# A change to a kernel

A Trainium2 kernel in raw Bass. Each change is traced through the code before it is run; then its result is given, and at the end why.

## The inputs

From the reference program:

~~~python
kernel_name = 'mk_macaron_d1_jaxref_r8_06abbe'
_drawn_inputs = setup_inputs
def setup_inputs(seed: int=0):
    np.random.seed(seed)
    _w = jnp.asarray
    def _L0_attn_setup():
        import jax, jax.numpy as jnp
        import numpy as np
        EMBED = 128
        HEADS = 16
        key = jax.random.key(seed)
        ks = jax.random.split(key, 6)
        N, S = (1, 512)
        half = EMBED // 2
        x = jax.random.normal(ks[0], (N, S, EMBED), dtype=jnp.float32)
        Wq = jax.random.normal(ks[1], (half, half), dtype=jnp.float32) * 0.02
        Wk = jax.random.normal(ks[2], (half, half), dtype=jnp.float32) * 0.02
        Wv = jax.random.normal(ks[3], (half, half), dtype=jnp.float32) * 0.02
        Wo = jax.random.normal(ks[4], (EMBED, half), dtype=jnp.float32) * 0.02
        bo = jnp.zeros((EMBED,), dtype=jnp.float32)
        return {'x': x, 'Wq': Wq, 'Wk': Wk, 'Wv': Wv, 'Wo': Wo, 'bo': bo}
    _L0_attn_in = _L0_attn_setup()
    def _L0_ffn_setup():
        import jax, jax.numpy as jnp
        import numpy as np
        E, TOP_K, D, H = (8, 2, 128, 256)
        B, S = (2, 256)
        key = jax.random.key(seed)
        ks = jax.random.split(key, 10)
        s = 0.02
        return {'x': jax.random.normal(ks[0], (B, S, D), dtype=jnp.float32), 'gate_w': jax.random.normal(ks[1], (E, D), dtype=jnp.float32) * s, 'gate_b': jnp.zeros((E,), dtype=jnp.float32), 'w0': jax.random.normal(ks[2], (E, H, D), dtype=jnp.float32) * s, 'b0': jnp.zeros((E, H), dtype=jnp.float32), 'w1': jax.random.normal(ks[3], (E, H, D), dtype=jnp.float32) * s, 'b1': jnp.zeros((E, H), dtype=jnp.float32), 'w2': jax.random.normal(ks[4], (E, D, H), dtype=jnp.float32) * s, 'b2': jnp.zeros((E, D), dtype=jnp.float32)}
    _L0_ffn_in = _L0_ffn_setup()
    _d = {'L0_attn_x': _L0_attn_in['x'], 'L0_attn_Wq': _L0_attn_in['Wq'], 'L0_attn_Wk': _L0_attn_in['Wk'], 'L0_attn_Wv': _L0_attn_in['Wv'], 'L0_attn_Wo': _L0_attn_in['Wo'], 'L0_attn_bo': _L0_attn_in['bo'], 'L0_ffn_gate_w': _L0_ffn_in['gate_w'], 'L0_ffn_gate_b': _L0_ffn_in['gate_b'], 'L0_ffn_w0': _L0_ffn_in['w0'], 'L0_ffn_b0': _L0_ffn_in['b0'], 'L0_ffn_w1': _L0_ffn_in['w1'], 'L0_ffn_b1': _L0_ffn_in['b1'], 'L0_ffn_w2': _L0_ffn_in['w2'], 'L0_ffn_b2': _L0_ffn_in['b2']}
    _x0 = _d['L0_attn_x']
    _d['L0_attn_x'] = jax.random.normal(jax.random.fold_in(jax.random.key(seed), 1), (16, 256, 128), dtype=_x0.dtype)
    del _x0
    return _d
def setup_inputs(seed=0):
    import zlib
    import numpy as np
    out = dict(_drawn_inputs(seed))
    spreads = {'L0_attn_bo': (0.0, 0.1),
     'L0_ffn_gate_b': (0.0, 0.1),
     'L0_ffn_b0': (0.0, 0.8),
     'L0_ffn_b1': (0.0, 0.8),
     'L0_ffn_b2': (0.0, 0.1)}
    factors = {'L0_attn_Wq': 8.0,
     'L0_attn_Wk': 8.0,
     'L0_attn_Wv': 8.0,
     'L0_attn_Wo': 8.0,
     'L0_ffn_w0': 8.0,
     'L0_ffn_w1': 8.0,
     'L0_ffn_w2': 7.903}
    for name, (base, spread) in spreads.items():
        noise = np.random.default_rng([zlib.crc32(name.encode()), seed]).standard_normal(out[name].shape)
        drawn = base * np.exp(spread * noise) if base else spread * noise
        out[name] = jnp.asarray(drawn.astype(out[name].dtype))
    for name, factor in factors.items():
        out[name] = (out[name] * factor).astype(out[name].dtype)
    return out
~~~

## The kernel

This version passes the check below. Parts that the changes do not touch are left out, as marked.

~~~python
from contextlib import ExitStack
import concourse.bass as bass
from concourse import mybir
ALU = mybir.AluOpType
ACT = mybir.ActivationFunctionType
AX = mybir.AxisListType
F32 = mybir.dt.float32
F32R = mybir.dt.float32r
BF16 = mybir.dt.bfloat16
U32 = mybir.dt.uint32
I32 = mybir.dt.int32
P = 128
NB, S = 16, 256
TOKENS = NB * S
TILES = TOKENS // P
E, HID = 8, 256
CH = HID // P
UNITS = E * CH
T = 512
TG = T // P
GROUPS = TOKENS // T
NH, DH, HALF = 16, 4, 64
EPS = 1e-5
SLOTS = 256
REGION = TOKENS + SLOTS
LISTED = (2 * TOKENS + E * (SLOTS - 1)) // SLOTS
SPARE = LISTED - 2 * TOKENS // SLOTS
ROWS = E * REGION + SPARE * SLOTS
LIMITS = TOKENS // SLOTS
W1H, W1L, W0H, W0L, W2H, W2L = (i * HID for i in range(6))
WCOLS = 6 * HID
# ... lines 32 to 34 left out
DUMP = LISTED * SLOTS
def wait(eng, sem, value):
    if value > 0:
        eng.wait_ge(sem, value)
def macaron(nc, x, gate_wT, gate_b, w0T, b0T, w1T, b1T, w2T, b2, wqT, wkT, wvT, woT, bo, out):
    x_dram = x.rearrange("b (p j) d -> p b j d", j=2)
    out_dram = out.rearrange("b (p j) d -> p b j d", j=2)
    kq_dram = nc.dram_tensor("kq_pieces", [NB, 4, 2, HALF, S], BF16)
    x_rows = nc.dram_tensor("x_rows", [ROWS, XCOLS], F32)
    y_rows = nc.dram_tensor("y_rows", [LISTED * SLOTS, P], F32)
    y_tokens = nc.dram_tensor("y_tokens", [2 * TOKENS + DUMP, P], F32)
    with ExitStack() as ctx:
        def sb(name, shape, dt=F32):
            return ctx.enter_context(nc.sbuf_tensor(name, shape, dt))
# ... lines 49 to 51 left out
        before = sb("before", [P, P], BF16)
        ones = sb("ones", [P, P], BF16)
        w_table = sb("w_table", [P, E, WCOLS], F32R)
# ... lines 55 to 65 left out
        ps = ctx.enter_context(nc.psum_tensor("ps", [P, 8, T], F32))
# ... lines 67 to 69 left out
        route = router(nc, ctx, xs, const, ps, x_rows)
        blocks = experts(nc, ctx, route, const, w_table, b_table, ps, x_rows, y_rows, y_tokens)
        attn = attention(nc, ctx, xs, ident, identb, wqk_hi, wqk_lo, wv_hi, wv_lo, wo_hi, wo_lo, bo_sb,
                         neg_half, kq_dram, ps, route, blocks, y_rows)
        first_ffn(nc, ctx, xs, x_dram, const, numbers_i, numbers, identb, w_table, b_table,
# ... lines 75 to 79 left out
def router(nc, c, xs, const, ps, x_rows):
    BANKS = ((6, 7), (2,))
    RX = 4
    def sb(n, shape, dt=F32):
        return c.enter_context(nc.sbuf_tensor(f"route_{n}", shape, dt))
    def sem(n):
        return c.enter_context(nc.semaphore(f"route_{n}"))
# ... lines 87 to 97 left out
    w12, rows = sb("w12", [P, 2, 2 * TILES]), sb("rows", [P, 2, 2 * TILES], U32)
# ... lines 99 to 116 left out
    list_step, list_ready = sem("list_step"), sem("list_ready")
# ... lines 118 to 159 left out
    def act_hi(act, g):
        act.wait_ge(xT_ready, g + 1)
        wait(act, logits_ready, g)
        nc.scalar.activation(x_hi[:], ps[:, bank(g), :], ACT.Copy).then_inc(xhi_done, 1)
# ... lines 164 to 197 left out
    def dve_weights(dve, g):
        dve.wait_ge(tanh_ready, g + 1)
        cols = slice(g * TG, (g + 1) * TG)
        nc.vector.tensor_scalar(w12[:, 0, cols], th[:], 0.25, 0.25, ALU.mult, ALU.add)
        nc.vector.tensor_scalar(w12[:, 1, cols], th[:], -0.25, 0.25, ALU.mult, ALU.add).then_inc(w12_done, 1)
# ... lines 203 to 222 left out
        o = ps[:, bank(g), 64:64 + TG * E]
        if g % GROUPS == GROUPS - 1:
            pe.wait_ge(run_ready, g + g // GROUPS + 2)
            pe.matmul(ps[:, bank(g), 96:96 + E], const["ones"][:], run[:, GROUPS % 2], start=True, stop=True)
        pe.matmul(o, const["before"][:], hot[:].rearrange("p t e -> p (t e)"), start=True, stop=False)
        for t in range(TG - 1):
            pe.matmul(o[:, (t + 1) * E:], const["ones"][:], hot[:, t].unsqueeze(1).broadcast_to([P, TG - 1 - t, E]),
                      start=False, stop=False)
        mm = pe.matmul(o, const["ones"][:], run[:, g % 2].unsqueeze(1).broadcast_to([P, TG, E]), start=False, stop=True)
        mm.then_inc(pos_ready, 1)
    def dve_positions(dve, g):
        dve.wait_ge(pos_ready, g + 1)
        o = ps[:, bank(g), 64:64 + TG * E].rearrange("p (t e) -> p t e", e=E)
        nc.vector.tensor_tensor(prod[:], pick[:, g % GROUPS], o.unsqueeze(1).broadcast_to([P, 2, TG, E]), ALU.mult).then_inc(prod_done, 1)
        dve.wait_ge(prod_done, g + 1)
        nc.vector.tensor_reduce(place[:], prod[:], AX.X, ALU.add).then_inc(place_done, 1)
        dve.wait_ge(place_done, g + 1)
        nc.vector.scalar_tensor_tensor(out=rows[:, :, g * TG:(g + 1) * TG], in0=top_f[:].rearrange("p t r -> p r t"),
                                       scalar=float(REGION), in1=place[:], op0=ALU.mult, op1=ALU.add).then_inc(rows_ready, 1)
    def pool_send(pool, g, ts=range(TG)):
        pool.wait_ge(rows_ready, g + 1)
        if g < RX:
            pool.wait_ge(marks_blank, 1)
        wait(pool, marked, 2 * (g - GROUPS + 1))
        for t in ts:
            for r in range(2):
                to = bass.IndirectOffsetOnAxis(ap=rows[:, r, g * TG + t:g * TG + t + 1], axis=0)
                nc.gpsimd.indirect_dma_start(out=x_rows[:, :], out_offset=to, in_=xn[:, g % RX, t, :],
                                             in_offset=None).then_inc(sent[g % RX], 16)
    def all_sent(eng, turn):
        for i in range(RX):
            eng.wait_ge(sent[i], 16 * 2 * TG * len(range(i, GROUPS * (turn + 1), RX)))
    def dve_list(dve, turn):
        last = GROUPS * (turn + 1) - 1
        dve.wait_ge(pos_ready, last + 1)
        total, done = ps[:, bank(last), 96:96 + E], 11 * turn
        nc.vector.tensor_tensor(tail_row[:, turn], total, const["base"], ALU.add).then_inc(list_ready, 1)
        nc.vector.tensor_tensor(over[:], total.unsqueeze(2).broadcast_to([P, E, LIMITS]),
                                const["limit"].unsqueeze(1).broadcast_to([P, E, LIMITS]), ALU.is_gt).then_inc(list_step, 1)
        dve.wait_ge(list_step, done + 1)
        nc.vector.tensor_reduce(blocks[:], over[:], AX.X, ALU.add).then_inc(list_step, 1)
        dve.wait_ge(list_step, done + 2)
        nc.vector.tensor_tensor(summed[:], blocks[:].unsqueeze(1).broadcast_to([P, E, E]),
                                const["upto"].rearrange("p (a b) -> p a b", b=E), ALU.mult).then_inc(list_step, 1)
        nc.vector.tensor_scalar(skip[:], blocks[:], -float(SLOTS), float(REGION), ALU.mult, ALU.add).then_inc(list_step, 1)
        dve.wait_ge(list_step, done + 4)
        nc.vector.tensor_reduce(ends[:], summed[:], AX.X, ALU.add).then_inc(list_step, 1)
        dve.wait_ge(list_step, done + 5)
        nc.vector.tensor_scalar(ended[:], ends[:], const["block"], None, ALU.is_le).then_inc(list_step, 1)
        dve.wait_ge(list_step, done + 6)
        nc.vector.tensor_tensor(skips[:], ended[:], skip[:], ALU.mult).then_inc(list_step, 1)
        nc.vector.tensor_reduce(expert[:], ended[:], AX.X, ALU.add).then_inc(list_step, 1)
        dve.wait_ge(list_step, done + 8)
        nc.vector.tensor_reduce(start[:], skips[:], AX.X, ALU.add).then_inc(list_step, 1)
        nc.vector.tensor_scalar(listed[:, turn, 1:2], expert[:], float(E - 1), None, ALU.min).then_inc(list_ready, 1)
        dve.wait_ge(list_step, done + 9)
        nc.vector.tensor_tensor(listed[:, turn, 0:1], start[:], const["first_row"], ALU.add).then_inc(list_ready, 1)
        nc.vector.scalar_tensor_tensor(out=closed[:], in0=ends[:], scalar=-float(SLOTS), in1=const["base"],
                                       op0=ALU.mult, op1=ALU.add).then_inc(list_step, 1)
        dve.wait_ge(list_step, done + 10)
        nc.vector.scalar_tensor_tensor(out=gap[:], in0=blocks[:], scalar=float(SLOTS), in1=closed[:],
                                       op0=ALU.mult, op1=ALU.add).then_inc(list_step, 1)
    def dve_find(dve, turn):
        dve.wait_ge(list_step, 11 * (turn + 1))
        nc.vector.tensor_tensor(gaps[:], pick[:].rearrange("p g r t e -> p (g r t) e"),
                                gap[:].unsqueeze(1).broadcast_to([P, GROUPS * 2 * TG, E]), ALU.mult).then_inc(find_step, 1)
        dve.wait_ge(find_step, 2 * turn + 1)
        nc.vector.tensor_reduce(moved[:], gaps[:], AX.X, ALU.add).then_inc(find_step, 1)
        dve.wait_ge(find_step, 2 * turn + 2)
        own = rows[:, :, turn * TILES:(turn + 1) * TILES].rearrange("p r (g t) -> p g r t", t=TG)
        nc.vector.tensor_tensor(y_at[:, turn], own, moved[:].rearrange("p (g r t) -> p g r t", r=2, t=TG),
                                ALU.subtract).then_inc(found, 1)
    def y_offset(turn, tile, r):
        g, t = divmod(tile, TG)
        return bass.IndirectOffsetOnAxis(ap=y_at[:, turn, g, r, t:t + 1], axis=0)
    return dict(begin=begin, blank=blank, pool_rstd=pool_rstd, dve_stats=dve_stats, dve_norm=dve_norm, pe_transpose=pe_transpose,
                act_hi=act_hi, dve_lo=dve_lo, pe_logits=pe_logits, dve_top=dve_top, act_tanh=act_tanh,
                dve_weights=dve_weights, dve_pick=dve_pick, pe_positions=pe_positions, dve_positions=dve_positions,
                pool_send=pool_send, dve_list=dve_list, dve_find=dve_find, found=found, y_offset=y_offset, all_sent=all_sent, list_ready=list_ready, listed=listed,
                tail_row=tail_row, w12=w12)
# ... lines 303 to 309 stand in the diff
        return c.enter_context(nc.semaphore(f"experts_{n}"))
# ... lines 311 to 317 stand in the diff
    hi_done, lo_done, y_ready, y_copied = sem("hi_done"), sem("lo_done"), sem("y_ready"), sem("y_copied")
    yT_ready, rows_done = sem("yT_ready"), sem("rows_done")
    m = {}
    def allocate(late, turn):
        def sb(n, shape, dt=F32):
            m[n] = late.enter_context(nc.sbuf_tensor(f"experts{turn}_{n}", shape, dt))
        sb("x", [P, XR, 2, XCOLS])
        sb("w", [P, WR, WCOLS], F32R)
        sb("b", [P, WR, BCOLS])
        sb("x_hi", [P, 2, SLOTS], F32R)
        sb("x_lo", [P, 2, SLOTS], F32R)
        sb("silu", [P, 2, CH, SLOTS])
        sb("act", [P, 2, CH, SLOTS])
        sb("act_hi", [P, AR, CH, SLOTS], F32R)
        sb("act_lo", [P, AR, CH, SLOTS], F32R)
        sb("y", [P, 2, SLOTS])
        sb("y_tokens", [P, YR, 2, P])
        if turn:
            sb("row", [P, 2, 2])
            m["to"] = late.enter_context(nc.sbuf_tensor("experts1_to", [P, IR, 2], U32))
    def steps(turn, before, after):
        own = range(turn * LISTED, (turn + 1) * LISTED)
        return range(own.start - before, own.stop + after), own
    def wait_out(eng, j):
        first = len(range(j % YR, LISTED, YR))
        uses = j // YR + 1
        wait(eng, y_out[j % YR], 16 * min(uses, first))
        wait(eng, y_sent[j % YR], 32 * (uses - first))
    def pe_x(pe, j):
        pe.wait_ge(x_in[j % XR], 16 * (j // XR + 1))
        wait(pe, xlo_done, j)
        for i in range(2):
            mm = pe.transpose(ps[:, XT, i * P:(i + 1) * P], m["x"][:, j % XR, i, 0:P], const["ident"][:])
# ... lines 351 to 359 stand in the diff
            wait(pe, free, CH * (j - 1))
            for k in range(CH):
                o = ps[:, bank, k * SLOTS:(k + 1) * SLOTS]
                pe.matmul(o, w[:, w_hi + k * P:w_hi + (k + 1) * P], hi, start=True, stop=False)
                pe.matmul(o, w[:, w_hi + k * P:w_hi + (k + 1) * P], lo, start=False, stop=False)
                mm = pe.matmul(o, w[:, w_lo + k * P:w_lo + (k + 1) * P], hi, start=False, stop=True)
            mm.then_inc(ready, 1)
    def pe_second(pe, j):
        pe.wait_ge(hi_done, j + 1)
        wait(pe, y_copied, j)
        w, o = m["w"][:, j % WR], ps[:, Y, 0:SLOTS]
        for k in range(CH):
            hi = m["act_hi"][:, j % AR, k]
            pe.matmul(o, w[:, W2H + k * P:W2H + (k + 1) * P], hi, start=(k == 0), stop=False)
            pe.matmul(o, w[:, W2L + k * P:W2L + (k + 1) * P], hi, start=False, stop=False)
        pe.wait_ge(lo_done, j + 1)
        for k in range(CH):
            mm = pe.matmul(o, w[:, W2H + k * P:W2H + (k + 1) * P], m["act_lo"][:, j % AR, k], start=False, stop=(k == CH - 1))
        mm.then_inc(y_ready, 1)
    def pe_rows(pe, j):
        pe.wait_ge(y_copied, j + 1)
        wait(pe, rows_done, j)
        for i in range(2):
            mm = pe.transpose(ps[:, YT, i * P:(i + 1) * P], m["y"][:, j % 2, i * P:(i + 1) * P], const["ident"][:])
        mm.then_inc(yT_ready, 1)
    def pe(pe, turn):
        js, own = steps(turn, AHEAD, ROW_LAG)
        for j in js:
            if j in own:
                pe_first(pe, j)
            if j + AHEAD in own:
                pe_x(pe, j + AHEAD)
            if j - Y_LAG in own:
                pe_second(pe, j - Y_LAG)
            if j - ROW_LAG in own:
                pe_rows(pe, j - ROW_LAG)
    def act_silu(act, j, k):
        act.wait_ge(h1_ready, j + 1)
        wait(act, act_done, CH * (j - 1))
        nc.scalar.activation(m["silu"][:, j % 2, k], ps[:, H1[j % 2], k * SLOTS:(k + 1) * SLOTS], ACT.Silu,
                             bias=m["b"][:, j % WR, B1 + k:B1 + k + 1]).then_inc(silu_done, 1)
    def act_xhi(act, j):
        act.wait_ge(xT_ready, j + 1)
        wait(act, h0_ready, j - 1)
        nc.scalar.activation(m["x_hi"][:, j % 2, :], ps[:, XT, 0:SLOTS], ACT.Copy).then_inc(xhi_done, 1)
    def act_hi(act, j):
        act.wait_ge(act_done, CH * (j + 1))
        wait(act, y_ready, j - AR + 1)
        nc.scalar.activation(m["act_hi"][:, j % AR].rearrange("p k t -> p (k t)"),
                             m["act"][:, j % 2].rearrange("p k t -> p (k t)"), ACT.Copy).then_inc(hi_done, 1)
    def act_y(act, j):
        act.wait_ge(y_ready, j + 1)
        wait(act, yT_ready, j - 1)
        nc.scalar.activation(m["y"][:, j % 2, :], ps[:, Y, 0:SLOTS], ACT.Identity,
# ... lines 414 to 428 stand in the diff
            if j + AHEAD in own:
                act_xhi(act, j + AHEAD)
            if j in own:
                act_hi(act, j)
            if j - Y_LAG in own:
                act_y(act, j - Y_LAG)
    def dve_act(dve, j, k):
        dve.wait_ge(h0_ready, j + 1)
        dve.wait_ge(silu_done, CH * j + k + 1)
        wait(dve, lo_done, j - 1)
        nc.vector.scalar_tensor_tensor(out=m["act"][:, j % 2, k], in0=ps[:, H0[j % 2], k * SLOTS:(k + 1) * SLOTS],
                                       scalar=m["b"][:, j % WR, B0 + k:B0 + k + 1], in1=m["silu"][:, j % 2, k],
                                       op0=ALU.add, op1=ALU.mult).then_inc(act_done, 1)
    def dve_xlo(dve, j):
        dve.wait_ge(xhi_done, j + 1)
        nc.vector.tensor_tensor(m["x_lo"][:, j % 2, :], ps[:, XT, 0:SLOTS], m["x_hi"][:, j % 2, :].bitcast(F32),
                                ALU.subtract).then_inc(xlo_done, 1)
    def dve_lo(dve, j):
        dve.wait_ge(hi_done, j + 1)
        wait(dve, y_ready, j - AR + 1)
        nc.vector.tensor_tensor(m["act_lo"][:, j % AR], m["act"][:, j % 2], m["act_hi"][:, j % AR].bitcast(F32),
                                ALU.subtract).then_inc(lo_done, 1)
    def dve_rows(dve, j):
        dve.wait_ge(yT_ready, j + 1)
        wait_out(dve, j - YR)
# ... lines 454 to 460 stand in the diff
        nc.vector.scalar_tensor_tensor(out=m["row"][:, j % 2].unsqueeze(2), in0=marks[:, :, 0:1],
                                       scalar=m["b"][:, j % WR, BE:BE + 1], in1=marks[:, :, 1:2],
                                       op0=ALU.not_equal, op1=ALU.add).then_inc(row_found, 1)
        dve.wait_ge(row_found, j - LISTED + 1)
        nc.vector.scalar_tensor_tensor(out=m["to"][:, j % IR, :], in0=const["dumped"], scalar=float((j - LISTED) * SLOTS),
# ... lines 466 to 478 stand in the diff
            if j + AHEAD in own:
                dve_xlo(dve, j + AHEAD)
            if j - ROW_LAG in own:
                dve_rows(dve, j - ROW_LAG)
            if turn and j in own:
                dve_to(dve, j)
            if j in own:
                dve_lo(dve, j)
    def pool_weights(pool):
        pool.wait_ge(route["list_ready"], 3)
        for j in range(LISTED):
            e = pool.value_load(route["listed"][j:j + 1, 0, 1:2], min_val=0, max_val=E - 1)
            wait(pool, y_copied, j - WR + 1)
            nc.gpsimd.tensor_copy(m["w"][:, j % WR], w_table[:, bass.ds(e, 1), :].rearrange("p a w -> p (a w)")).then_inc(w_ready, 1)
# ... lines 493 to 520 stand in the diff
                to = bass.IndirectOffsetOnAxis(ap=m["to"][:, j % IR, i:i + 1], axis=0)
                nc.gpsimd.indirect_dma_start(out=y_tokens[:, :], out_offset=to, in_=m["y_tokens"][:, j % YR, i, :],
                                             in_offset=None).then_inc(y_sent[j % YR], 16)
    def sp_list(sp, turn):
        sp.wait_ge(route["list_ready"], 3 * turn + 1)
        for e in range(E):
            at = sp.value_load(route["tail_row"][0:1, turn, e:e + 1], min_val=0, max_val=e * REGION + TOKENS)
            sp.dma_start(x_rows[bass.ds(at, SLOTS), :].rearrange("(p i) d -> p i d", i=2), const["no_rows"][:]).then_inc(tails, 16)
        sp.wait_ge(route["list_ready"], 3 * (turn + 1))
        route["all_sent"](sp, turn)
        sp.wait_ge(tails, 16 * E * (turn + 1))
    def sp_x(sp, j):
        turn, i = divmod(j, LISTED)
        at = sp.value_load(route["listed"][i:i + 1, turn, 0:1], min_val=0, max_val=ROWS - SLOTS)
        wait(sp, xT_ready, j - XR + 1)
        wait(sp, to_ready, j - XR - LISTED + 1)
        sp.dma_start(m["x"][:, j % XR], x_rows[bass.ds(at, SLOTS), :].rearrange("(p i) d -> p i d", i=2)).then_inc(x_in[j % XR], 16)
    def sp_first(sp):
        sp_list(sp, 0)
        js, own = steps(0, XR, ROW_LAG)
        for j in js:
            if j + XR in own:
                sp_x(sp, j + XR)
            n = j - ROW_LAG
            if n in own:
                sp.wait_ge(rows_done, n + 1)
                sp.dma_start(y_rows[n * SLOTS:(n + 1) * SLOTS, :].rearrange("(p i) d -> p i d", i=2), m["y_tokens"][:, n % YR]).then_inc(y_out[n % YR], 16)
    def sp_second(sp):
        sp_list(sp, 1)
        js, own = steps(1, XR, 0)
        for j in js:
            if j + XR in own:
                sp_x(sp, j + XR)
    def all_out(eng, turn):
        for j in range(LISTED * (turn + 1) - YR, LISTED * (turn + 1)):
            wait_out(eng, j)
    return dict(allocate=allocate, pe=pe, act=act, dve=dve, pool_weights=pool_weights, pool_scatter=pool_scatter,
                sp_first=sp_first, sp_second=sp_second, all_out=all_out)
def attention(nc, c, xs, ident, identb, wqk_hi, wqk_lo, wv_hi, wv_lo, wo_hi, wo_lo, bo_sb,
              neg_half, kq_dram, ps, route, blocks, y_rows):
    NJ = 4
    HG = NH // NJ
    KP, KM = 24, 27
    SCALE = float(P // NH) ** -0.5
    UR = NH
    SBK, O, MISC_A, MISC_B = (3, 4), 5, 6, 7
    SA = (0, 1) * 8
    def sb(n, shape, dt=F32):
        return c.enter_context(nc.sbuf_tensor(f"attn_{n}", shape, dt))
    def sem(n):
        return c.enter_context(nc.semaphore(f"attn_{n}"))
    YG = 4
    qa, ka, va = [], [], []
    ones_rows = sb("ones_rows", [3, S], BF16)
    stats, mv = sb("stats", [P, 2, 6]), sb("mv", [P, 2, 2])
    vare, rstd = sb("vare", [P, 2]), sb("rstd", [P, 2])
    xn = sb("xn", [P, 2, 2, HALF])
    xT = sb("xT", [P, S], F32R)
    kqp = sb("kqp", [P, 3, S], BF16)
    rem = sb("rem", [P, S])
    spare = sb("spare", [P, 1])
    yg = pt = nm = nmr = mp = mT = oT = rsum = otok = osp = oTs = None
    mp_zero, slot0_zeroed = sem("mp_zero"), sem("slot0_zeroed")
    zeroed, ones_made, ones_in, v_init = sem("zeroed"), sem("ones_made"), sem("ones_in"), sem("v_init")
    bn_done, stats_ready, rstd_done, xn_ready = sem("bn_done"), sem("stats_ready"), sem("rstd_done"), sem("xn_ready")
    vare_ready = sem("vare_ready")
    xT_ready, xhi_done, xT_split = sem("xT_ready"), sem("xhi_done"), sem("xT_split")
    proj_ready, p0_done, v_copied = sem("proj_ready"), sem("p0_done"), sem("v_copied")
    rem_done, p1_done, pieces_ready = sem("rem_done"), sem("p1_done"), sem("pieces_ready")
    pieces_out, ops_in = sem("pieces_out"), sem("ops_in")
    rows_ready, max_done = sem("rows_ready"), sem("max_done")
    m0_done, mr_done, m1_done, m_ready = sem("m0_done"), sem("mr_done"), sem("m1_done"), sem("m_ready")
    mT_ready, mT_copied, m_in = sem("mT_ready"), sem("mT_copied"), sem("m_in")
    cols_ready, exp_done, pv_done = sem("cols_ready"), sem("exp_done"), sem("pv_done")
    oT_copied, otok_ready, recip_done, norm_done = sem("oT_copied"), sem("otok_ready"), sem("recip_done"), sem("norm_done")
    ohi_done, osp_ready, oTs_ready, oTs_copied = sem("ohi_done"), sem("osp_ready"), sem("oTs_ready"), sem("oTs_copied")
    y_ready, x_updated, bias_added = sem("y_ready"), sem("x_updated"), sem("bias_added")
    gathered, scaled = [sem(f"gathered{i}") for i in range(YG)], sem("scaled")
    summed, combined = sem("summed"), sem("combined")
    def first(v, n=1):
# ... lines 601 to 608 left out
    def misc_uses(s, bank):
        uses = []
        for name in ("project", "xT", "otok0") if bank == MISC_A else ("mT", "otok1", "oTs", "out"):
            b = s + BATCH[name]
            semaphore = dict(project=rem_done, xT=xT_split, otok0=norm_done, mT=mT_copied, otok1=norm_done,
                             oTs=oTs_copied, out=x_updated)[name]
            value = dict(otok0=2 * b + 1, otok1=2 * b + 2).get(name, b + 1)
            uses.append((name, b, semaphore, value))
        return [u for u in uses if valid(u[1])]
    def misc_free(eng, b, bank, name):
        s = b - BATCH[name]
        before = misc_uses(s - 1, bank)
        uses = before + misc_uses(s, bank)
        at = len(before) + [u[0] for u in misc_uses(s, bank)].index(name)
        if at:
            _, _, semaphore, value = uses[at - 1]
            wait(eng, semaphore, value)
# ... lines 626 to 704 left out
    def pe_out(pe, b):
# ... lines 706 to 711 left out
        mm.then_inc(y_ready, 1)
# ... lines 713 to 749 left out
    def act_xhi(act, b):
# ... lines 751 to 753 left out
        nc.scalar.activation(xT[:], ps[:, MISC_A, 0:S], ACT.Copy).then_inc(xhi_done, 1)
    def act_mT(act, b):
# ... lines 756 to 758 left out
        nc.scalar.activation(mT[:], ps[0:3 * NH, MISC_B, 0:P].bitcast(BF16), ACT.Copy).then_inc(mT_copied, 1)
    def act_project(act, b, sl):
# ... lines 761 to 763 left out
        nc.scalar.activation(kqp[:, 0, :], ps[:, MISC_A, 0:S], ACT.Copy).then_inc(p0_done, 1)
# ... lines 765 to 768 left out
        nc.scalar.activation(va[sl][:, :, :, 0:DH],
                             ps[:, MISC_A, S:S + 2 * HALF].rearrange("p (c h d) -> p c h d", c=2, d=DH),
                             ACT.Copy).then_inc(v_copied, 1)
    def act_oT(act, b, pair):
# ... lines 773 to 775 left out
        nc.scalar.activation(oT[:], ps[:, O, :], ACT.Copy).then_inc(oT_copied, 1)
    def act_oTs(act, b):
        wait(act, oTs_ready, b + 1)
        if not first(b):
            wait(act, y_ready, b)
        nc.scalar.activation(oTs[:], ps[:, MISC_B, 0:S], ACT.Copy).then_inc(oTs_copied, 1)
    def act_piece1(act, b):
        wait(act, rem_done, b + 1)
        nc.scalar.activation(kqp[:, 1, :], rem[:], ACT.Copy).then_inc(p1_done, 1)
# ... lines 785 to 949 left out
    def dve_residual(dve, b):
        wait(dve, y_ready, b + 1)
# ... lines 952 to 1000 left out
    def sp_operands(sp, b, sl):
# ... lines 1002 to 1017 left out
        rows = kq_dram[b].rearrange("a i (d h) t -> (a i d) (h t)", d=DH)
        sp.dma_start(qv[r:KM, :], rows[5 * DH:5 * DH + KM - r]).then_inc(ops_in, 16)
# ... lines 1020 to 1072 left out
    def run():
        nonlocal yg, pt, nm, nmr, mp, mT, oT, rsum, otok, osp, oTs
        with ExitStack() as late:
            def sb(n, shape, dt=F32):
                return late.enter_context(nc.sbuf_tensor(f"attn_{n}", shape, dt))
# ... lines 1078 to 1092 left out
            block = late.enter_context(nc.Block())
# ... lines 1094 to 1131 left out
def first_ffn(nc, c, xs, x_dram, const, numbers_i, numbers, identb, w_table, b_table, dram, attn_weights, x_rows,
# ... lines 1133 to 1135 left out
    PIECE = E // 2
    with ExitStack() as late:
        def sb(name, shape, dt=F32):
            return late.enter_context(nc.sbuf_tensor(f"first_{name}", shape, dt))
        def sem(name):
            return c.enter_context(nc.semaphore(f"first_{name}"))
        staged = sb("staged", [P, 3, E * HID])
# ... lines 1143 to 1155 left out
        for i in range(6):
            w, half = divmod(i, 2)
            es = slice(half * PIECE, (half + 1) * PIECE)
            raw = staged[:, w, half * PIECE * HID:(half + 1) * PIECE * HID].rearrange("p (e h) -> p e h", h=HID)
            hi_at, lo_at = ((W1H, W1L), (W0H, W0L), (W2H, W2L))[w]
            parts.append((raw, w_table[:, es, hi_at:hi_at + HID], w_table[:, es, lo_at:lo_at + HID], w_loaded[i], 16))
        for raw, hi, lo in ((wqk_f, wqk_hi, wqk_lo), (wv_f, wv_hi, wv_lo), (wo_f, wo_hi, wo_lo)):
            parts.append((raw[:], hi[:], lo[:], attn_loaded, 16 * 9))
        def act_split(act, i):
            raw, hi, _, loaded, count = parts[i]
            act.wait_ge(loaded, count)
            nc.scalar.activation(hi, raw, ACT.Copy).then_inc(hi_done, 1)
# ... lines 1168 to 1175 left out
        block = late.enter_context(nc.Block())
# ... lines 1177 to 1191 left out
        def _(act):
# ... lines 1193 to 1197 left out
            nc.scalar.activation(gw_hl[:, 0:E], staged_gw[:], ACT.Copy).then_inc(gate_hi, 1)
            nc.scalar.activation(gw_h0[:, 0:E], staged_gw[:], ACT.Copy).then_inc(gate_hi, 1)
            nc.scalar.activation(gw_h0[:, E:2 * E], empty[:], ACT.Copy).then_inc(gate_hi, 1)
# ... lines 1201 to 1208 left out
            for i, at in ((0, B0), (1, B1)):
                nc.scalar.activation(b_table[:, :, at:at + CH], staged_b[:, i].rearrange("p (e k) -> p e k", k=CH),
                                     ACT.Copy).then_inc(b_copied, 1)
            blocks["act"](act, 0)
        @block.gpsimd
        def _(pool):
# ... lines 1215 to 1224 left out
            for cols, pattern, step in ((slice(0, 8), [[1, E]], 0), (slice(8, 24), [[SLOTS, LIMITS]], 0),
                                        (slice(24, 32), [[REGION, E]], 0), (slice(32, 96), [[1, E], [-1, E]], 0),
                                        (slice(96, 97), [[0, 1]], 1), (slice(97, 98), [[0, 1]], SLOTS)):
                nc.gpsimd.iota(numbers_i[:, cols], pattern=pattern, base=0, channel_multiplier=step).then_inc(iota_made, 1)
# ... lines 1229 to 1239 left out
            pool.wait_ge(upto_done, 3)
            blocks["pool_weights"](pool)
        @block.vector
        def _(dve):
            nc.vector.memset(const["neg_half"][:], -0.5).then_inc(const_made, 1)
            nc.vector.memset(empty[:], 0.0).then_inc(empty_made, 1)
            nc.vector.memset(no_rows[:], 0.0).then_inc(zeros_made, 1)
            route["blank"](dve)
            nc.vector.memset(ones_f[:], 1.0).then_inc(const_made, 1)
            dve.wait_ge(x_loaded[0], 16)
            route["begin"](dve, 0)
            route["dve_stats"](dve, 0)
            route["dve_norm"](dve, 0)
            dve.wait_ge(gate_hi, 3)
            nc.vector.tensor_tensor(gw_hl[:, E:2 * E], staged_gw[:], gw_hl[:, 0:E].bitcast(F32),
                                    ALU.subtract).then_inc(gate_split, 1)
            dve.wait_ge(x_loaded[1], 16)
            route["dve_stats"](dve, 1)
            route["dve_lo"](dve, 0)
            dve.wait_ge(iota_made, 8)
            nc.vector.tensor_copy(numbers[:], numbers_i[:]).then_inc(numbers_done, 1)
            dve.wait_ge(before_step, 2)
            nc.vector.tensor_copy(const["before"][:], before_f[:]).then_inc(copies_done, 1)
            dve.wait_ge(const_made, 2)
            nc.vector.tensor_copy(const["ones"][:], ones_f[:]).then_inc(copies_done, 1)
            dve.wait_ge(ident_step, 2)
            nc.vector.tensor_copy(identb[:], ident[:]).then_inc(copies_done, 1)
            dve.wait_ge(numbers_done, 1)
            nc.vector.tensor_scalar(const["upto"], const["upto"], 0.0, None, ALU.is_ge).then_inc(upto_done, 1)
            dve.wait_ge(zeros_out, 16 * NB)
            nc.vector.memset(no_rows[:, :, TWICE:XCOLS], NOBODY).then_inc(upto_done, 1)
            nc.vector.tensor_copy(b_table[:, :, BE:BE + 1], const["iota"].unsqueeze(2)).then_inc(upto_done, 1)
            route["dve_norm"](dve, 1)
            for g in range(GROUPS):
                route["dve_top"](dve, g)
                if g + 2 < GROUPS:
                    dve.wait_ge(x_loaded[g + 2], 16)
                    route["dve_stats"](dve, g + 2)
                route["dve_pick"](dve, g)
                if g + 1 < GROUPS:
                    route["dve_lo"](dve, g + 1)
                route["dve_positions"](dve, g)
                if g + 2 < GROUPS:
                    route["dve_norm"](dve, g + 2)
                route["dve_weights"](dve, g)
                for i in split(g) if 0 < g < GROUPS - 1 else ():
                    dve_split(dve, i)
            dve.wait_ge(upto_done, 3)
            route["dve_list"](dve, 0)
            for i in split(GROUPS - 1):
                dve_split(dve, i)
            route["dve_find"](dve, 0)
            blocks["dve"](dve, 0)
        @block.sync
        def _(sp):
            for g in range(1, GROUPS):
                sp.dma_start(x_group(g), x_dram[:, 2 * g:2 * g + 2]).then_inc(x_loaded[g], 16)
            for i in range(6):
                w, half = divmod(i, 2)
                cols = slice(half * PIECE * HID, (half + 1) * PIECE * HID)
                sp.dma_start(staged[:, w, cols], dram[("w1", "w0", "w2")[w]][:, cols]).then_inc(w_loaded[i], 16)
            for i, name in enumerate(("b0", "b1")):
                sp.dma_start(staged_b[:, i], dram[name]).then_inc(b_loaded, 16)
            with nc.allow_non_contiguous_dma("one element a partition"):
                sp.dma_start(b_table[:, :, B2:B2 + 1], dram["b2"].rearrange("e (d o) -> d e o", o=1)).then_inc(b_loaded, 16)
            sp.dma_start(bo_sb[:], dram["bo"].partition_broadcast(P)).then_inc(attn_loaded, 16)
            for dst, name in ((wqk_f[0:HALF, 0:HALF], "wk"), (wqk_f[HALF:P, 0:HALF], "wk"),
                              (wqk_f[0:HALF, HALF:P], "wq"), (wqk_f[HALF:P, HALF:P], "wq"),
                              (wv_f[0:HALF, :], "wv"), (wv_f[HALF:P, :], "wv"),
                              (wo_f[0:HALF, :], "wo"), (wo_f[HALF:P, :], "wo")):
                sp.dma_start(dst, dram[name]).then_inc(attn_loaded, 16)
            sp.wait_ge(zeros_made, 1)
            for b in range(NB):
                sp.dma_start(kq_dram[b, 3, 0, 0:3 * NH].rearrange("(n i) t -> n (i t)", i=2),
                             no_rows[0:3 * NH // 2].rearrange("p i d -> p (i d)")[:, 0:2 * P].bitcast(BF16)).then_inc(zeros_out, 16)
            sp.wait_ge(upto_done, 3)
            sp.dma_start(x_rows[E * REGION:ROWS, :].rearrange("(s p i) d -> p s (i d)", p=P, i=2),
                         no_rows[:].rearrange("p i d -> p (i d)").unsqueeze(1).broadcast_to([P, SPARE, 2 * XCOLS])).then_inc(zeros_out, 16)
            sp.wait_ge(zeros_out, 16 * (NB + 1))
            blocks["sp_first"](sp)
# ... lines 1320 to 1326 stand in the diff
        blocks["allocate"](late, 1)
        block = late.enter_context(nc.Block())
        @block.tensor
        def _(pe):
            blocks["pe"](pe, 1)
        @block.scalar
        def _(act):
            blocks["act"](act, 1)
        @block.gpsimd
        def _(pool):
            blocks["pool_scatter"](pool)
        @block.vector
# ... lines 1339 to 1345 stand in the diff
                        i = nc.vector.scalar_tensor_tensor(out=xs[:, tile, :], in0=y[:, b, t, r, :],
                                                           scalar=route["w12"][:, r, TILES + tile:TILES + tile + 1],
                                                           in1=xs[:, tile, :], op0=ALU.mult, op1=ALU.add)
                    i.then_inc(done, 1)
                    if r == 0:
                        dve.wait_ge(half_done, b + 1)
        @block.sync
        def _(sp):
            blocks["sp_second"](sp)
# ... lines 1355 to 1361 stand in the diff
            sp.wait_ge(stored, 16 * NB)
def kernel(L0_attn_x, L0_attn_Wq, L0_attn_Wk, L0_attn_Wv, L0_attn_Wo, L0_attn_bo, L0_ffn_gate_w,
           L0_ffn_gate_b, L0_ffn_w0, L0_ffn_b0, L0_ffn_w1, L0_ffn_b1, L0_ffn_w2, L0_ffn_b2):
    import numpy as np
    import concourse.bacc as bacc
    from concourse import mybir as mb
    from concourse.bass_utils import run_bass_kernel_spmd
    def np32(a):
        return np.asarray(a)
    def head_minor(w):
        return np32(w).reshape(NH, DH, HALF).transpose(1, 0, 2).reshape(HALF, HALF)
    arrays = {
        "x": np32(L0_attn_x),
        "gate_wT": np32(L0_ffn_gate_w).T,
        "gate_b": np32(L0_ffn_gate_b).reshape(E),
        "w0T": np32(L0_ffn_w0).transpose(2, 0, 1).reshape(P, E * HID),
        "b0T": np32(L0_ffn_b0).reshape(UNITS, P).T,
        "w1T": np32(L0_ffn_w1).transpose(2, 0, 1).reshape(P, E * HID),
        "b1T": np32(L0_ffn_b1).reshape(UNITS, P).T,
        "w2T": np32(L0_ffn_w2).reshape(E, P, CH, P).transpose(3, 0, 2, 1).reshape(P, E * HID),
        "b2": np32(L0_ffn_b2),
        "wqT": head_minor(L0_attn_Wq).T,
        "wkT": head_minor(L0_attn_Wk).T,
        "wvT": np32(L0_attn_Wv).T,
        "woT": np32(L0_attn_Wo).T,
        "bo": np32(L0_attn_bo),
    }
    arrays = {k: np.ascontiguousarray(v) for k, v in arrays.items()}
    nc = bacc.Bacc("TRN2", target_bir_lowering=False, num_devices=1)
    aps = {k: nc.dram_tensor(k, v.shape, F32, kind="ExternalInput").ap() for k, v in arrays.items()}
    out = nc.dram_tensor("out", (NB, S, P), F32, kind="ExternalOutput").ap()
    macaron(nc, **aps, out=out)
    r = run_bass_kernel_spmd(nc, [arrays], core_ids=[0])
    return r.results[0]["out"]
~~~

## The check

Each version is built for the chip and then run in the instruction-level simulator with its race detector on. The run must end, and the outputs must be finite and agree with the reference within bounds. A version can fail by a data race, a semaphore race, a deadlock, NaN or inf, wrong values, a read of memory that it has not written, or a refusal by the build. The simulator fills memory that was never written with NaN and refuses most reads of bytes that still belong to an earlier tile.

## Change 1, to the kernel above

~~~diff
--- before.py
+++ after.py
@@ -303,7 +303,6 @@
 def experts(nc, c, route, const, w_table, b_table, ps, x_rows, y_rows, y_tokens):
     XR, WR, AR, YR = 4, 4, 3, 3
     IR = 6
-    W_AHEAD, AT_ONCE = 2, 13
     H1, H0, XT, Y, YT = (0, 1), (2, 3), 4, 5, 6
     AHEAD, Y_LAG, ROW_LAG = 2, 2, 3
     def sem(n):
@@ -311,7 +310,7 @@
     tails = sem("tails")
     x_in, y_out = [sem(f"x_in{i}") for i in range(XR)], [sem(f"y_out{i}") for i in range(YR)]
     y_sent = [sem(f"y_sent{i}") for i in range(YR)]
-    w0_ready, w2_ready, to_ready = sem("w0_ready"), sem("w2_ready"), sem("to_ready")
+    w_in, to_ready = [sem(f"w_in{i}") for i in range(WR)], sem("to_ready")
     row_found = sem("row_found")
     w_ready, xT_ready, xhi_done, xlo_done = sem("w_ready"), sem("xT_ready"), sem("xhi_done"), sem("xlo_done")
     h1_ready, h0_ready, silu_done, act_done = sem("h1_ready"), sem("h0_ready"), sem("silu_done"), sem("act_done")
@@ -351,9 +350,8 @@
         mm.then_inc(xT_ready, 1)
     def pe_first(pe, j):
         pe.wait_ge(xlo_done, j + 1)
-        pe.wait_ge(w_ready, 2 * (j + 1))
-        wait(pe, w0_ready, j - LISTED + 1)
-        wait(pe, w2_ready, j - LISTED + 1)
+        pe.wait_ge(w_ready, 2 * min(j + 1, LISTED) + max(j + 1 - LISTED, 0))
+        wait(pe, w_in[j % WR], 16 * len(range(j, LISTED - 1, -WR)))
         w, hi, lo = m["w"][:, j % WR], m["x_hi"][:, j % 2, :], m["x_lo"][:, j % 2, :]
         for bank, w_hi, w_lo, ready, free in ((H1[j % 2], W1H, W1L, h1_ready, silu_done),
                                               (H0[j % 2], W0H, W0L, h0_ready, act_done)):
@@ -414,15 +412,7 @@
                              bias=m["b"][:, j % WR, B2:B2 + 1]).then_inc(y_copied, 1)
     def act(act, turn):
         js, own = steps(turn, AHEAD, Y_LAG)
-        if turn:
-            act.wait_ge(route["list_ready"], 6)
-        es = {}
         for j in js:
-            n = j + W_AHEAD
-            if turn and n in own:
-                if n not in es:
-                    es = {i: expert_of(act, i) for i in own[n - own.start:n - own.start + AT_ONCE]}
-                act_w2(act, n, es[n])
             if j in own:
                 for k in range(CH):
                     act_silu(act, j, k)
@@ -454,7 +444,7 @@
         nc.vector.tensor_copy(m["y_tokens"][:, j % YR], ps[:, YT, 0:SLOTS].rearrange("p (i d) -> p i d", d=P)).then_inc(rows_done, 1)
     def dve_to(dve, j):
         dve.wait_ge(x_in[j % XR], 16 * (j // XR + 1))
-        dve.wait_ge(w_ready, 2 * (j + 1))
+        dve.wait_ge(w_ready, j + 1 + LISTED)
         wait_out(dve, j - IR)
         marks = m["x"][:, j % XR, :, FIRST:XCOLS]
         wait(dve, to_ready, j - LISTED - 1)
@@ -466,13 +456,7 @@
                                        in1=m["row"][:, j % 2], op0=ALU.add, op1=ALU.min).then_inc(to_ready, 1)
     def dve(dve, turn):
         js, own = steps(turn, AHEAD, ROW_LAG)
-        es = {}
         for j in js:
-            n = j + W_AHEAD
-            if turn and n in own:
-                if n not in es:
-                    es = {i: expert_of(dve, i) for i in own[n - own.start:n - own.start + AT_ONCE]}
-                dve_w0(dve, n, es[n])
             if j in own:
                 for k in range(CH):
                     dve_act(dve, j, k)
@@ -493,28 +477,19 @@
             nc.gpsimd.tensor_copy(m["b"][:, j % WR], b_table[:, bass.ds(e, 1), :].rearrange("p a w -> p (a w)")).then_inc(w_ready, 1)
     def expert_of(eng, j):
         return eng.value_load(route["listed"][j - LISTED:j - LISTED + 1, 1, 1:2], min_val=0, max_val=E - 1)
-    def part(j, e, at):
-        cols = slice(at, at + 2 * HID)
-        return m["w"][:, j % WR, cols], w_table[:, bass.ds(e, 1), cols].rearrange("p a w -> p (a w)")
-    def pool_w1(pool, j):
+    def pool_bring(pool, j):
         e = expert_of(pool, j)
         wait(pool, y_copied, j - WR + 1)
         wait(pool, to_ready, j - WR - LISTED + 1)
-        nc.gpsimd.tensor_copy(*part(j, e, W1H)).then_inc(w_ready, 1)
+        pool.dma_start(m["w"][:, j % WR], w_table[:, bass.ds(e, 1), :].rearrange("p a w -> p (a w)")).then_inc(w_in[j % WR], 16)
         nc.gpsimd.tensor_copy(m["b"][:, j % WR], b_table[:, bass.ds(e, 1), :].rearrange("p a w -> p (a w)")).then_inc(w_ready, 1)
-    def act_w2(act, j, e):
-        wait(act, y_ready, j - WR + 1)
-        nc.scalar.activation(*part(j, e, W2H), ACT.Copy).then_inc(w2_ready, 1)
-    def dve_w0(dve, j, e):
-        wait(dve, h0_ready, j - WR + 1)
-        nc.vector.tensor_copy(*part(j, e, W0H)).then_inc(w0_ready, 1)
     def pool_scatter(pool):
         pool.wait_ge(route["list_ready"], 6)
         for j in range(LISTED, LISTED + WR - 1):
-            pool_w1(pool, j)
+            pool_bring(pool, j)
         for j in range(LISTED, 2 * LISTED):
             if j + WR - 1 < 2 * LISTED:
-                pool_w1(pool, j + WR - 1)
+                pool_bring(pool, j + WR - 1)
             pool.wait_ge(rows_done, j + 1)
             pool.wait_ge(to_ready, j - LISTED + 1)
             for i in range(2):
@@ -1320,7 +1295,7 @@
 def second_ffn(nc, c, xs, out_dram, y_tokens, route, blocks):
     with ExitStack() as late:
         y = late.enter_context(nc.sbuf_tensor("second_y", [P, NB, 2, 2, P], F32))
-        y_in = [c.enter_context(nc.semaphore(f"second_y_in{i}")) for i in range(4)]
+        y_in = [c.enter_context(nc.semaphore(f"second_y_in{i}")) for i in range(2)]
         half_done = c.enter_context(nc.semaphore("second_half_done"))
         x_done = c.enter_context(nc.semaphore("second_x_done"))
         stored = c.enter_context(nc.semaphore("second_stored"))
@@ -1339,7 +1314,7 @@
         def _(dve):
             blocks["dve"](dve, 1)
             for b in range(NB):
-                dve.wait_ge(y_in[b // 4], 16 * 4)
+                dve.wait_ge(y_in[b // 8], 16 * 8)
                 for r, done in ((0, half_done), (1, x_done)):
                     for t in range(2):
                         tile = 2 * b + t
@@ -1355,7 +1330,7 @@
             blocks["all_out"](sp, 1)
             for b in range(NB):
                 rows = y_tokens[b * 2 * S:(b + 1) * 2 * S, :].rearrange("(p i) d -> p (i d)", i=4)
-                sp.dma_start(y[:, b].rearrange("p t r d -> p (t r d)"), rows).then_inc(y_in[b // 4], 16)
+                sp.dma_start(y[:, b].rearrange("p t r d -> p (t r d)"), rows).then_inc(y_in[b // 8], 16)
             for b in range(NB):
                 sp.wait_ge(x_done, b + 1)
                 sp.dma_start(out_dram[:, b], xs[:, 2 * b:2 * b + 2, :]).then_inc(stored, 16)
~~~

### Trace

1. The hunks, in order.
 - `experts` constants: `W_AHEAD, AT_ONCE` go.
 - Semaphores: `w0_ready`, `w2_ready` go; `w_in[0..3]` comes.
 - `pe_first`: a new `w_ready` formula and a wait on `w_in[j % WR]`.
 - `act`: loses its `list_ready` wait, its expert loads and `act_w2`.
 - `dve_to`: new `w_ready` value.
 - `dve`: loses the expert loads and `dve_w0`.
 - Pool: `part`, `pool_w1`, `act_w2`, `dve_w0` become `pool_bring`, one DMA of the whole `m["w"]` slot plus the Pool copy of `m["b"]`.
 - `second_ffn`: `y_in` goes from 4 to 2 semaphores, waited at 16 * 8, indexed `b // 8`.

2. Constants. `LISTED = (8192 + 8*255)//256 = 10232//256 = 39`. Turn 0 covers j = 0..38 and turn 1 covers j = 39..77. WR = 4, so slots are j % 4. Names removed: `w0_ready`, `w2_ready`, `es`, `part`, `act_w2`, `dve_w0` have no printed use left in `experts`, and `expert_of` is still used by `pool_bring`. The semaphore total is +4 -2 in `experts` and -2 in `second_ffn`, so it is unchanged.

3. `w_ready`. Turn 0 increments it twice per j in `pool_weights` (the w copy and the b copy), giving 78 at the end. Turn 1 increments it once per j, by the b copy.
 - `pe_first` asks 2*min(j+1, 39) + max(j-38, 0): j=0 gives 2, j=38 gives 78, j=39 gives 79, j=58 gives 98, j=77 gives 117. The total produced is 78 + 39 = 117.
 - `dve_to` runs only with `turn` set and asks j+40: 79 at j=39 and 117 at j=77.
 All increments come from one Pool stream whose b copies are issued in order of j. The counts agree.

4. `w_in`. `16 * len(range(j, LISTED - 1, -WR))` is 0 for j ≤ 38, so turn 0 waits on nothing. j=39 is slot 3: range(39, 38, -4) has length 1, so 16. j=43 gives 32. j=42 is slot 2, its first use: 16. j=77 is slot 1: 77, 73, ..., 41 is 10 entries, so 160. Slot 1 uses in turn 1 are 41, 45, ..., 77, ten DMAs at +16 each. The last wait is met exactly.

5. Can two DMAs on one `w_in` semaphore be in flight together, so that partial increments mix? The DMA for j follows `wait(pool, y_copied, j - WR + 1)`. For j=43 that is 40, so `act_y(39)` has finished. It waited `y_ready` 40 from `pe_second(39)`, which follows `pe_first(39)` on PE, which waited `w_in[3]` ≥ 16. So DMA 39 had fully landed and been waited for before DMA 43 is issued. One per slot is in flight, as the Trainium skill's DMA page asks of shared completion semaphores.

6. Can the DMA overwrite a slot still being read? The readers of `m["w"]` slot 3 for j=39 are `pe_first(39)` and `pe_second(39)`. `y_ready` is on the last matmul of `pe_second(39)`, and the Trainium skill's TensorE page states that matmuls complete in program order. `y_copied` 40 therefore orders both before the DMA. No other engine touches `m["w"]` in turn 1 now, since `act_w2` and `dve_w0` are gone. The write-after-write on the slot closes through step 5.

7. Is every column PE reads written? The slot `m["w"][:, j % WR]` is WCOLS = 1536 wide, W1H to W2L, and the DMA copies all 1536 from `w_table`. `pe_first` waits `w_in` before reading W1 and W0, and `pe_second` of the same j comes two trips later on PE, so W2 is covered too. `w_table` is filled by the first block's splits, and turn 1's block is later; its whole content was already read in turn 0 and by the old turn-1 copies through the same name.

8. `m["b"]`. The Pool copy of slot j waits `y_copied` j-3 and `to_ready` j-42. Readers of the previous use j-4: `act_silu` and `dve_act` (both upstream of `y_copied` through `act_done`, `hi_done`, `lo_done`), `act_y` itself, and `dve_to(j-4)`, whose `to_ready` count is j-4-39+1 = j-42. All are covered. The new readers: ACT's bias read follows `h1_ready`, after PE's `w_ready` wait; `dve_act` follows `h0_ready`; `dve_to` waits `w_ready` directly.

9. Waits lost with the removed blocks. ACT's `list_ready` 6 guarded only its loads of `listed`; ACT and DVE no longer read it. Pool still opens with `pool.wait_ge(route["list_ready"], 6)`, and SP has `sp_list(sp, 1)`. The removed `y_ready` and `h0_ready` waits guarded only the w writes. `act_hi`, `dve_lo`, `act_xhi` keep their own waits. Nothing remaining leaned on them.

10. Does the new wait make a cycle? Pool brings 39, 40, 41 first, needing `y_copied` 36, 37, 38, already met by turn 0. In trip j it brings j+3, then waits `rows_done` j+1. Take `pe_first(43)`: it needs trip 40's bring, which needs `y_copied` 40 and trip 39 done, that is `rows_done` 40 and `to_ready` 1. `dve_rows(39)` sits in DVE trip 42, after `pe_rows(39)` in PE trip 42; both precede trip 43. `act_y(39)` is in ACT trip 41. `dve_to(39)` is in DVE trip 39. None needs `pe_first(43)`. DVE trip 42's `dve_act(42)` needs w of 42, brought in trip 39 before any `rows_done` wait. The last bring is 77, in trip 74; later trips skip it by the `if`. The loop is acyclic.

11. Operand legality. The DMA is SBUF to SBUF on the Pool queue, 128 partitions from dim 0, one 6144-byte run per partition, with a register offset only in the free dimension. Both ends are F32R. The Trainium skill's DMA page says that an F32R destination counts as a cast and that casts belong to GpSimd; the DMA is issued there. The values in `w_table` came out of the F32R splits, so they should pass unchanged. Same shape both sides after the rearrange: [128, 1536]. Does the builder take an F32R matmul operand written by DMA? No printed line or Trainium skill page refuses it; this remains a small residue.

12. Pool register use: one `value_load` per j, as `pool_w1` had, feeding the DMA and one copy. The address is taken at issue, so a later load of e for j+1 cannot alter an issued DMA.

13. `y_in`. NB = 16; b // 8 is 0 for b = 0..7 and 1 for b = 8..15. Each semaphore receives 8 × 16 = 128, and DVE waits `16 * 8` = 128, the full total. No intermediate count is trusted, so sharing is sound. All 16 loads are issued by SP before its first `x_done` wait, so DVE cannot be starved.

14. Weighing. No fault followed. The riskiest new access is the DMA into `m["w"][:, j % WR]` against PE's reads of the old and new contents; `wait(pool, y_copied, j - WR + 1)` closes the old side and the `w_in[j % WR]` wait in `pe_first` the new. What is left is the chance of a builder refusal over the dynamic F32R copy. The forecast is a pass.

Verdict before the run: it passes the check (chance of passing: 88 in 100).

### Result

The version passed the check. It also gave the right result on a Trainium2 chip.

## Why change 1 passed

A near version deadlocked:

~~~text
DeadlockException: Deadlock detected!
simulate(): machine quiescent with 5 timeline(s) still parked — deadlock:
  Core 0: PE waits for PL, PL waits for DVE, DVE waits for PE.
  Core 0: PE is stuck at I-12126 (EventSemaphore, just before kernel.py:361): experts_w_ready (Sem152) is 81 and must be >= 82. PL I-14056 (TensorCopy, kernel.py:485) would add 1, but comes 11 instructions after I-14032, where PL is stuck; 35 more instructions would add to it.
[cut]
~~~

From that version to this one:

~~~diff
--- before.py
+++ after.py
@@ -486,9 +486,9 @@
     def pool_scatter(pool):
         pool.wait_ge(route["list_ready"], 6)
-        for j in range(LISTED, LISTED + WR - 2):
+        for j in range(LISTED, LISTED + WR - 1):
             pool_bring(pool, j)
         for j in range(LISTED, 2 * LISTED):
-            if j + WR - 2 < 2 * LISTED:
-                pool_bring(pool, j + WR - 2)
+            if j + WR - 1 < 2 * LISTED:
+                pool_bring(pool, j + WR - 1)
             pool.wait_ge(rows_done, j + 1)
             pool.wait_ge(to_ready, j - LISTED + 1)
~~~

In turn 1 Pool fetches weights and scatters results in one stream, so a fetch placed after a `rows_done` wait must not be one that the wait itself depends on. The rule comes from the code.

`rows_done` 40 comes from `dve_rows(39)`, in DVE trip 42. It follows `dve_act(42)`, which waits for `h0_ready` 43 from `pe_first(42)`. `pe_rows(39)` also stands behind `pe_first(42)`. That call asks `w_ready` for 78 + 4 = 82 and `w_in[2]` for 16. Weights 42 must therefore be issued before Pool waits for `rows_done` 40.

With `pool_bring(pool, j + WR - 1)`, trip 39 brings 42 and then waits. Its own waits are for `y_copied` 39, the full count of turn 0, and `to_ready` 0, so it goes ahead. Trip j likewise brings j + 3 before the wait that needs it; `ROW_LAG` is 3.

The near version used `WR - 2`: the first loop brought 39 and 40, trip 39 brought 41, and 42 was left for trip 40, behind the wait for `rows_done` 40. `w_ready` then stops at 78 + 3 = 81. The message says just that: PE is stuck because `experts_w_ready` is 81 and must be >= 82, with PE waiting for PL, PL for DVE and DVE for PE. That PL's stuck I-14032 is the `rows_done` wait is likely; the printed part does not name it.

The trace in hindsight. The forecast was right. Step 10 decided it: it placed `dve_rows(39)` in DVE trip 42, put the bring of 42 in trip 39 "before any `rows_done` wait", and found no cycle; the near version's 81 against 82 confirms that dependence. Recounted, 117 for `w_ready`, 160 for the last `w_in[1]` wait and 128 for `y_in` all hold. The result settles step 11's open doubt: the builder takes the F32R copy by DMA at a register offset, and the run on the chip gave the right result. Step 7 relied partly on left-out lines for the filling of `w_table`; step 12's claim about the address register cites no line or page.

To carry over. When one in-order stream both prefetches operands and waits for results of a lagging stage, count which prefetch that stage's loop trip needs and check that it is issued before the wait. Here a lookahead of `WR - 1` = 3 matches `ROW_LAG` = 3, and `WR - 2` deadlocks.
